# A change to a kernel

A Trainium2 kernel in Tile. Each change is traced through the code before it is run; then its result is given, and at the end why.

## The inputs

From the reference program:

~~~python
kernel_name = 'mk_sandwich_d1_jaxref_r4_0ae248'
_drawn_inputs = setup_inputs
def setup_inputs(seed: int=0):
    np.random.seed(seed)
    _w = jnp.asarray
    def _L0_attn_setup():
        import jax, jax.numpy as jnp
        import numpy as np
        B, S, D = (4, 512, 256)
        H, K = (16, 64)
        EPS = 0.001
        key = jax.random.key(seed)
        ks = jax.random.split(key, 11)
        s = 0.02
        return {'x': jax.random.normal(ks[0], (B, S, D), jnp.float32), 'Wq': jax.random.normal(ks[1], (D, H, K), jnp.float32) * s, 'bq': jnp.zeros((H, K), jnp.float32), 'Wk': jax.random.normal(ks[2], (D, H, K), jnp.float32) * s, 'bk': jnp.zeros((H, K), jnp.float32), 'Wv': jax.random.normal(ks[3], (D, H, K), jnp.float32) * s, 'bv': jnp.zeros((H, K), jnp.float32), 'Wo': jax.random.normal(ks[4], (H, K, D), jnp.float32) * s, 'bo': jnp.zeros((D,), jnp.float32), 'gamma': jnp.ones((D,), jnp.float32), 'beta': jnp.zeros((D,), jnp.float32)}
    _L0_attn_in = _L0_attn_setup()
    def _L0_ffn_setup():
        import jax, jax.numpy as jnp
        import numpy as np
        DIM = 256
        HIDDEN = 768
        SCALE = 1.0 / 127.0
        def _dequant(w_int, dtype):
            return w_int.astype(dtype) * jnp.asarray(SCALE, dtype)
        key = jax.random.key(seed)
        k_x, k_g, k_u, k_d = jax.random.split(key, 4)
        x = jax.random.normal(k_x, (4, 512, DIM), dtype=jnp.float32)
        w_gate = jax.random.randint(k_g, (HIDDEN, DIM), -127, 128, dtype=jnp.int32)
        w_up = jax.random.randint(k_u, (HIDDEN, DIM), -127, 128, dtype=jnp.int32)
        w_down = jax.random.randint(k_d, (DIM, HIDDEN), -127, 128, dtype=jnp.int32)
        return {'x': x, 'w_gate': w_gate, 'w_up': w_up, 'w_down': w_down}
    _L0_ffn_in = _L0_ffn_setup()
    _d = {'L0_attn_x': _L0_attn_in['x'], 'L0_attn_Wq': _L0_attn_in['Wq'], 'L0_attn_bq': _L0_attn_in['bq'], 'L0_attn_Wk': _L0_attn_in['Wk'], 'L0_attn_bk': _L0_attn_in['bk'], 'L0_attn_Wv': _L0_attn_in['Wv'], 'L0_attn_bv': _L0_attn_in['bv'], 'L0_attn_Wo': _L0_attn_in['Wo'], 'L0_attn_bo': _L0_attn_in['bo'], 'L0_attn_gamma': _L0_attn_in['gamma'], 'L0_attn_beta': _L0_attn_in['beta'], 'L0_ffn_w_gate': _L0_ffn_in['w_gate'], 'L0_ffn_w_up': _L0_ffn_in['w_up'], 'L0_ffn_w_down': _L0_ffn_in['w_down']}
    _x0 = _d['L0_attn_x']
    _d['L0_attn_x'] = jax.random.normal(jax.random.fold_in(jax.random.key(seed), 1), (2, 2048, 256), dtype=_x0.dtype)
    del _x0
    return _d
def setup_inputs(seed=0):
    import zlib
    import numpy as np
    out = dict(_drawn_inputs(seed))
    spreads = {'L0_attn_bq': (0.0, 0.8),
     'L0_attn_bk': (0.0, 2.0),
     'L0_attn_bv': (0.0, 0.349),
     'L0_attn_bo': (0.0, 0.1),
     'L0_attn_gamma': (1.0, 0.2),
     'L0_attn_beta': (0.0, 0.1)}
    factors = {'L0_attn_Wq': 8.0, 'L0_attn_Wk': 8.0, 'L0_attn_Wv': 8.0}
    for name, (base, spread) in spreads.items():
        noise = np.random.default_rng([zlib.crc32(name.encode()), seed]).standard_normal(out[name].shape)
        drawn = base * np.exp(spread * noise) if base else spread * noise
        out[name] = jnp.asarray(drawn.astype(out[name].dtype))
    for name, factor in factors.items():
        out[name] = (out[name] * factor).astype(out[name].dtype)
    return out
~~~

## The kernel

This version passes the check below. Parts that the changes do not touch are left out, as marked.

~~~python
from contextlib import ExitStack
import concourse.bass as bass
import concourse.tile as tile
from concourse import mybir
from concourse.masks import make_identity
from concourse._compat import with_exitstack
F32 = mybir.dt.float32
F32R = mybir.dt.float32r
I32 = mybir.dt.int32
AF = mybir.ActivationFunctionType
ALU = mybir.AluOpType
AX = mybir.AxisListType
PSUM = bass.MemoryType.PSUM
P = 128
# ... lines 15 to 38 left out
):
    nc = tc.nc
    B, S, D = x.shape
    H, K = Wq.shape[1:]
    HID = w_gate.shape[0]
# ... lines 44 to 46 left out
    QB = 512
    NQ = S // QB
    QT = QB // P
    HC = HID // P
    TB = 512
# ... lines 52 to 55 left out
    const = ctx.enter_context(tc.tile_pool(name="const", bufs=1))
# ... lines 57 to 60 left out
    ones = const.tile([P, K], F32, name="ones")
    nc.vector.memset(ones, 1.0)
# ... lines 63 to 67 left out
    wd_dram = dram.tile([P, 2, HC, D], F32, name="wd_dram")
# ... lines 69 to 71 left out
    def f32(t):
        return t.bitcast(F32)
    def ln_stats(src_tiles, mv, t0):
        for i, s in enumerate(src_tiles):
# ... lines 76 to 107 left out
    sp = ctx.enter_context(tc.tile_pool(name="sp", bufs=2))
    hd = ctx.enter_context(tc.tile_pool(name="hd", bufs=1))
    ps_m = ctx.enter_context(tc.tile_pool(name="ps_m", bufs=2, space=PSUM))
    def bank():
        return ps_m.tile([P, 512], F32, tag="m", name="misc")
# ... lines 113 to 125 left out
    wo, accs, raws, ctxs = {}, {}, {}, {}
    def split(dst, src):
        nc.scalar.copy(dst[:, 0], src)
        nc.vector.tensor_tensor(dst[:, 1], src, f32(dst[:, 0]), ALU.subtract)
    def sum_item(u):
        ps = bank()
        a = accs.pop(u)
        for e in range(2):
            nc.tensor.matmul(
                ps[e * K : (e + 1) * K, :], ones, a[:, e, :], start=True, stop=True
# ... lines 136 to 139 left out
        cx = op.tile([P, QB], F32, tag="cx", name="cx")
        nc.vector.tensor_tensor(cx, ps, raws.pop(u), ALU.mult)
        t = op.tile([P, 2, QB], F32R, tag="cs", name="cs")
        split(t, cx)
        ctxs[u] = t
    def wo_item(u, half):
# ... lines 146 to 148 left out
        ps = bank().rearrange("p (q d) -> p q d", q=2)
        for i in range(2):
            s = slice((2 * half + i) * P, (2 * half + i + 1) * P)
            for n, (ci, wi) in enumerate(((0, 0), (0, 1), (1, 0))):
# ... lines 153 to 155 left out
        t0 = TT * c + 2 * half
        a = acc[:, t0 : t0 + 2, :]
        nc.vector.tensor_tensor(a, ps, a if p else rows(bo_bc, 2), ALU.add)
        if p == NP - 1:
            nc.sync.dma_start(
                out=attn_dram[b, c, :, 2 * half : 2 * half + 2, :],
                in_=a,
            )
        if half == 1:
            ctxs.pop(u)
    def wide(name):
        return hd.tile([P, 2, 512], F32, tag="ht", name=name)
    def head_jobs(b, j):
        c, half = j // 2, j % 2
        t0 = 2 * half
# ... lines 171 to 206 left out
        def j5():
            ps = bank()
# ... lines 209 to 223 left out
    def prep_jobs():
        jobs = []
        def piece(w, dst, o, i0):
# ... lines 227 to 230 left out
            ps = bank()
# ... lines 232 to 240 left out
        for w, dst, no, ni in (
            (w_gate, wg_dram, HC, DC),
            (w_up, wu_dram, HC, DC),
            (w_down, wd_dram, DC, HC),
# ... lines 245 to 260 left out
    last = units[-1]
    with ExitStack() as actx:
        bw = actx.enter_context(tc.tile_pool(name="bw", bufs=1))
# ... lines 264 to 267 left out
        ptp = actx.enter_context(tc.tile_pool(name="ptp", bufs=7))
# ... lines 269 to 276 left out
        wqk, wv, T1, QA, QBt, V, nm, pts, pvs, qn = ({} for _ in range(10))
        def raw_w():
            return wp.tile([P, 512], F32, tag="raw", name="raw_w", bufs=1)
        def load_wqk(b, p):
            r = raw_w().rearrange("p (i c n) -> p i c n", i=2, c=DC)
            for i, w in enumerate((Wq, Wk)):
# ... lines 283 to 323 left out
        def x_item(c, dc, t):
            ps = bank()
# ... lines 326 to 330 left out
            nc.scalar.copy(xh[:, dc, s], ps)
            nc.vector.tensor_tensor(xl[:, dc, s], ps, f32(xh[:, dc, s]), ALU.subtract)
        def proj(w, i, c):
            ps = bank()
# ... lines 335 to 343 left out
        def nat(ps, bias, q=""):
# ... lines 345 to 347 left out
            nc.vector.scalar_tensor_tensor(l, ps, bias, f32(h), ALU.add, ALU.subtract)
# ... lines 349 to 360 left out
        def q_proj(b, p, c):
            h, qn[b, p, c] = nat(proj(wqk[b, p], 0, c), bq_sb[:, p : p + 1], "q")
            a = qp.tile([P, 2, QB], F32R, tag="QA", name="QA", bufs=3)
# ... lines 364 to 366 left out
        def q_item(b, p, c):
            t = qp.tile([K + 1, 2, QB], F32R, tag="QB", name="QB")
            by_head(t[0:K], qn.pop((b, p, c)))
            QBt[b, p, c] = t
        def v_item(b, pg, vi):
# ... lines 372 to 375 left out
            ps = bank().rearrange("p (t n) -> p t n", t=2)
# ... lines 377 to 412 left out
        def m_item(u):
            n8 = sp.tile([P, 2 * QT], F32, tag="n8", name="n8")
            nc.vector.tensor_reduce(
                n8, nm.pop(u).rearrange("p e q c -> p (e q) c"), AX.X, ALU.min
            )
            for e in range(2):
                ps = bank()
# ... lines 420 to 422 left out
                nc.scalar.copy(QBt[u][K : K + 1, e, :], ps[0:1, :])
        def scores(u, kt, e):
            b, p, c = u
            if e == 0:
                pts[u, kt] = ptp.tile([P, 2, QB], F32, tag="pt", name="pt")
            pt = pts[u, kt]
            j = kt // 4
            s = slice((kt % 4) * P, (kt % 4 + 1) * P)
            ps = ps_t.tile([P, QB], F32, tag="t", name="t")
# ... lines 432 to 436 left out
            if kt == 1:
                accs[u] = sp.tile([P, 2, QB], F32, tag="acc", name="accs")
                nc.gpsimd.tensor_tensor(accs[u], pts[u, 0], pt, ALU.add)
            elif kt > 1:
                nc.gpsimd.tensor_tensor(accs[u], accs[u], pt, ALU.add)
        def pv(u, kt):
            b, p, c = u
            if kt == 0:
                pvs[u] = ps_pv.tile([P, QB], F32, tag="pv", name="pv")
            pt = pts.pop((u, kt))
# ... lines 447 to 456 left out
            if kt == NT - 1:
                raws[u] = op.tile([P, QB], F32, tag="raw", name="raw")
                nc.scalar.copy(raws[u], pvs.pop(u))
        prep = prep_jobs()
        def items(g):
# ... lines 462 to 480 left out
            if b == 0 and 2 <= g and prep:
                put(11, prep.pop(0))
# ... lines 483 to 526 left out
            if npair % 2 == 0:
# ... lines 528 to 530 left out
                for j, s in enumerate(vsteps[c]):
# ... lines 532 to 582 left out
        for g, u in enumerate(units):
            run_unit(g, u)
        for k in range(NT - GR, NT):
            pv(last, k)
    fs = ctx.enter_context(tc.tile_pool(name="fs", bufs=2))
# ... lines 588 to 594 left out
        t = fs.tile([P, 2, DC, TB], F32R, tag="xT", name="xT")
        nc.sync.dma_start(out=f32(t), in_=xT_dram[b, c])
        xTs[ch] = t
        t = fs.tile([P, TT, D], F32, tag="x1", name="x1")
        nc.sync.dma_start(out=t, in_=x1_dram[b, c])
        x1s[ch] = t
    def gate_up(ch, hc):
        xT = xTs[ch]
        gp = ps_g.tile([P, TB], F32, tag="g", name="gp")
        up = ps_g.tile([P, TB], F32, tag="u", name="up")
        for ps, w in ((gp, fwt[0]), (up, fwt[1])):
            n = 0
            for dc in range(DC):
                for wi, xi in ((0, 0), (0, 1), (1, 0)):
                    nc.tensor.matmul(
                        ps,
                        w[:, wi, dc, hc * P : (hc + 1) * P],
# ... lines 612 to 620 left out
        hf = fs.tile([P, TB], F32, tag="hf", name="hf")
        nc.vector.scalar_tensor_tensor(hf, up, WSCALE * WSCALE, gs, ALU.mult, ALU.mult)
        t = fh.tile([P, 2, TB], F32R, tag="hT", name="hT")
        nc.scalar.copy(t[:, 0], hf)
        nc.gpsimd.tensor_tensor(t[:, 1], hf, f32(t[:, 0]), ALU.subtract)
        hTs[ch, hc] = t
    def down(ch, g):
        b, c = chunks[ch]
        fp = ps_f.tile([P, 2, D], F32, tag="f", name="fp")
        for i in range(2):
            s = slice((2 * g + i) * P, (2 * g + i + 1) * P)
            n = 0
            for hc in range(HC):
                for hi, wi in ((0, 0), (0, 1), (1, 0)):
                    nc.tensor.matmul(
                        fp[:, i, :],
                        hTs[ch, hc][:, hi, s],
                        fwt[2 + hc // 2][:, wi, hc % 2, :],
                        start=n == 0,
                        stop=n == 3 * HC - 1,
# ... lines 641 to 643 left out
    def finish(ch, gs, late):
# ... lines 645 to 650 left out
        def f1():
# ... lines 652 to 654 left out
            for k, g in enumerate(gs):
# ... lines 656 to 659 left out
                eng = nc.vector if late else nc.gpsimd
                eng.tensor_tensor(o, o, x1s[ch][:, 2 * g : 2 * g + 2, :], ALU.add)
                eng = nc.sync if late else nc.gpsimd
                eng.dma_start(out=x_like(out, b, c)[:, 2 * g : 2 * g + 2, :], in_=o)
        return [f0, f1]
    rest = [lambda: sum_item(last), None, lambda: wo_item(last, 0), lambda: wo_item(last, 1)]
# ... lines 666 to 671 left out
    for ch in range(len(chunks)):
        for hc in range(HC):
            gate_up(ch, hc)
            if hc == 2 and 0 < ch < end:
                ffn_load(ch + 1)
            if rest:
                job = rest.pop(0)
                if job:
                    job()
            if ch > 0 and hc == 1:
# ... lines 682 to 684 left out
            if ch > 0 and hc == 1:
                late.pop(0)()
            if ch > 0 and hc == 3:
                late.pop(0)()
# ... lines 689 to 712 left out
):
    nc = tc.nc
    B, S, D = x.shape
    H, K = Wq.shape[1:]
    HID = w_gate.shape[0]
# ... lines 718 to 720 left out
    QB = 512
    NQ = S // QB
    QT = QB // P
    HC = HID // P
    TB = 512
# ... lines 726 to 729 left out
    const = ctx.enter_context(tc.tile_pool(name="const", bufs=1))
# ... lines 731 to 735 left out
    ones = const.tile([P, K], F32, name="ones")
    nc.vector.memset(ones, 1.0)
# ... lines 738 to 742 left out
    wd_dram = dram.tile([P, HC, D], F32, name="wd_dram")
# ... lines 744 to 748 left out
    NW = 2 * HC * DC // 2 + DC * HC // 2
# ... lines 750 to 752 left out
    def f32(t):
        return t.bitcast(F32)
    def ln_stats(src_tiles, mv, t0):
        for i, s in enumerate(src_tiles):
# ... lines 757 to 762 left out
    def rstd_steps(rs, nb, mv, n, eps, eng=None, bank=None, by=""):
        eng = eng or nc.vector
        def temp(k, name, dtype=F32):
            if bank is not None and name not in ("ng", "ny"):
                return bank[:, k * n : (k + 1) * n]
            return small["pool"].tile([P, n], dtype, tag=f"{name}{n}{by}", name=name, bufs=2)
        by = by if bank is not None else ""
        v = temp(0, "nv")
        eng.tensor_scalar(v, mv[:, :, 1], eps, None, ALU.add)
        g = temp(1, "ng", I32)
        eng.tensor_scalar(g, v.bitcast(I32), -0.5, 1597463007.0, ALU.mult, ALU.add)
        def stt(out, a, s, b, op0):
            if eng is nc.vector:
                eng.scalar_tensor_tensor(out, a, s, b, op0, ALU.mult)
            else:
                eng.tensor_scalar(a, a, s, None, op0)
                eng.tensor_tensor(out, a, b, ALU.mult)
        h = temp(2, "nh")
        eng.tensor_scalar(h, v, -0.5, None, ALU.mult)
        y = g.bitcast(F32)
        for i in range(3):
            t = temp(3, "nt")
            eng.tensor_tensor(t, h, y, ALU.mult)
            t2 = temp(4, "nu")
            eng.tensor_tensor(t2, t, y, ALU.mult)
            d = rs if i == 2 else temp(5, "ny")
            stt(d, t2, 1.5, y, ALU.add)
            y = d
            if i == 0:
                yield
        stt(nb, mv[:, :, 0], -1.0, rs, ALU.mult)
    def ln_apply(dst, src, rstd, nbias):
        nc.scalar.activation(dst, src, AF.Identity, bias=nbias, scale=rstd)
    def x_like(ap, b, c):
        return ap[b, c * TB : (c + 1) * TB, :].rearrange("(t p) d -> p t d", p=P)
    def x_chunk(b, c):
        return x_like(x, b, c)
    def rows(ap, n):
        return ap.unsqueeze(1).to_broadcast([P, n, D])
    aw = ctx.enter_context(tc.tile_pool(name="aw", bufs=1))
    kp = ctx.enter_context(tc.tile_pool(name="kp", bufs=6))
    op = ctx.enter_context(tc.tile_pool(name="op", bufs=1))
    sp = ctx.enter_context(tc.tile_pool(name="sp", bufs=2))
    hd = ctx.enter_context(tc.tile_pool(name="hd", bufs=1))
    banks = {}
    def bank():
        return banks["pool"].tile([P, 512], F32, tag="g", name="misc")
    def double():
        return banks["t"].tile([P, 2, 512], F32, tag="t", name="t")
    gamma_bc = aw.tile([P, D], F32, name="gamma_bc")
    nc.gpsimd.dma_start(out=gamma_bc, in_=gamma.partition_broadcast(P))
    beta_bc = aw.tile([P, D], F32, name="beta_bc")
    nc.gpsimd.dma_start(out=beta_bc, in_=beta.partition_broadcast(P))
    bq_sb = aw.tile([P, NP], F32, name="bq_sb")
    nc.gpsimd.dma_start(out=bq_sb, in_=bq.rearrange("(g t) k -> (t k) g", t=2))
    bk_sb = aw.tile([P, NP], F32, name="bk_sb")
    nc.gpsimd.dma_start(out=bk_sb, in_=bk.rearrange("(g t) k -> (t k) g", t=2))
    bo_bc = aw.tile([P, D], F32, name="bo_bc")
    nc.gpsimd.dma_start(out=bo_bc, in_=bo.partition_broadcast(P))
    xh = aw.tile([P, DC, S], F32R, tag="xh", name="xh")
    xl = aw.tile([P, DC, S], F32R, tag="xl", name="xl")
    acc = aw.tile([P, NT, D], F32, name="acc")
    wo, accs, pvs, raws, ctxs, sums, invs = ({} for _ in range(7))
    def split(dst, src):
        nc.scalar.copy(dst[:, 0], src)
# ... lines 828 to 837 stand in the diff
            for i in range(QT):
                nc.sync.dma_start(
                    out=few[:, e, i : i + 1],
                    in_=row[e * K : e * K + 1, i * P : (i + 1) * P].rearrange(
                        "o (q n) -> o q n", n=1
                    ),
                )
        sums[u] = few
    def first_part(u):
        r = raws[u] = op.tile([P, QB], F32, tag="rr", name="rr")
        nc.scalar.copy(r, pvs.pop(u)[:, 0, :])
# ... lines 849 to 858 stand in the diff
        f = op.tile([P, QB], F32, tag="cf", name="cf")
        nc.vector.tensor_tensor(f, pvs.pop(u)[:, 0, :], raws.pop(u), ALU.add)
        yield
        t = op.tile([P, 2, QB], F32R, tag="cs", name="cs", bufs=2)
        nc.scalar.copy(t[:, 0], f)
        nc.gpsimd.tensor_tensor(t[:, 1], f, f32(t[:, 0]), ALU.subtract)
        ctxs[u] = t
    def inv_item(u):
        t = op.tile([P, 2, QT], F32, tag="rc", name="rc")
        nc.vector.reciprocal(t, sums.pop(u))
        invs[u] = t
    def look(u):
        nc.gpsimd.tensor_tensor(inverse, inverse, invs[u], ALU.add)
    def wo_half(u, n, both=None):
        b, p, c = u
        t, w, inv = ctxs[u], wo[b, p], invs[u]
        ps = [both[:, e, :] if both is not None else end_bank() for e in range(2)]
        for i in range(2):
            s = slice((2 * n + i) * P, (2 * n + i + 1) * P)
            for k, (ci, wi) in enumerate(((0, 0), (0, 1), (1, 0))):
                for e in range(2):
                    nc.tensor.matmul(
                        ps[e][:, i * D : (i + 1) * D],
                        t[half(e), ci, s],
                        w[half(e), wi, :],
                        start=k == 0,
                        stop=k == 2,
                    )
        for e in range(2):
            for i in range(2):
                q = 2 * n + i
                a = acc[:, TT * c + q, :]
                nc.vector.scalar_tensor_tensor(
                    a, ps[e][:, i * D : (i + 1) * D], inv[:, e, q : q + 1], a, ALU.mult, ALU.add
                )
        if n == 1:
            ctxs.pop(u)
            if p == NP - 1 and (b == 0 or c == 0):
                nc.sync.dma_start(
                    out=attn_dram[b, c], in_=acc[:, TT * c : TT * (c + 1), :]
                )
    def head_job(b, c, eng=None):
        def norm(dst, src, eps):
            mv = st.tile([P, TT, 2], F32, tag="mvh", name="mvh")
            ln_stats([src[:, i, :] for i in range(TT)], mv, 0)
            rs = st.tile([P, TT], F32, tag="rsh", name="rsh")
            nb = st.tile([P, TT], F32, tag="nbh", name="nbh")
            ln_rstd(rs, nb, mv, TT, eps, eng)
            yield "R"
            for i in range(TT):
                ln_apply(dst[:, i, :], src[:, i, :], rs[:, i : i + 1], nb[:, i : i + 1])
        def tile(tag, name):
            return hd.tile([P, TT, D], F32, tag=tag, name=name)
        x0 = tile("hx", "hx")
        nc.sync.dma_start(out=x0, in_=x_chunk(b, c))
        y = tile("hy", "hy")
        nc.sync.dma_start(out=y, in_=attn_dram[b, c])
        yield "R"
        yield from norm(y, y, ATTN_EPS)
        nc.gpsimd.tensor_tensor(y, y, rows(gamma_bc, TT), ALU.mult)
# ... lines 919 to 928 left out
        ps = double()
# ... lines 930 to 940 left out
    def prep_jobs():
        jobs = []
        def piece(k, w, dst, o, i0):
# ... lines 944 to 947 left out
            nc.scalar.copy(f, src)
# ... lines 949 to 954 left out
            nc.scalar.copy(hi, ps[:, : 2 * P])
            nc.vector.tensor_tensor(t[:, 1, :], ps[:, : 2 * P], f32(hi), ALU.subtract)
# ... lines 957 to 963 left out
        for w, dst, no, ni in (
            (w_gate, wg_dram, HC, DC),
            (w_up, wu_dram, HC, DC),
            (w_down, wd_dram, DC, HC),
# ... lines 968 to 996 left out
    def own_job(ch):
        b, c = chunks[ch]
        y = own_y(ch)
        def norm(dst, src, eps, *then):
# ... lines 1001 to 1010 left out
            for n in range(0, TT, 2):
# ... lines 1012 to 1014 left out
                for out, t, op in then:
                    eng = nc.gpsimd
                    o = out[:, n : n + 2, :]
                    eng.tensor_tensor(o, o, t[:, n : n + 2, :], op)
# ... lines 1019 to 1034 left out
    last = units[-1]
    EV = mybir.EngineType
    def drain(job):
        for _ in job:
            pass
    with ExitStack() as actx:
        bw = actx.enter_context(tc.tile_pool(name="bw", bufs=1))
# ... lines 1042 to 1044 left out
        ptp = actx.enter_context(tc.tile_pool(name="ptp", bufs=10))
# ... lines 1046 to 1050 left out
        wqk, wv, KT, QN, shift, V, nm, pts, two = ({} for _ in range(9))
# ... lines 1052 to 1056 left out
        def load_w(i, b, p, raw=None):
# ... lines 1058 to 1064 left out
            nc.scalar.copy(t[:, 0], r)
            nc.gpsimd.tensor_tensor(t[:, 1], r, f32(t[:, 0]), ALU.subtract)
            wqk[i, b, p] = t
        def load_wv(b, pg, raw=None):
# ... lines 1069 to 1080 left out
            nc.scalar.copy(t[:, 0], r)
            nc.gpsimd.tensor_tensor(t[:, 1], r, f32(t[:, 0]), ALU.subtract)
            wv[b, pg] = t, bias
        def load_wo(b, p):
# ... lines 1085 to 1090 left out
            nc.scalar.copy(t[:, 0], r)
            nc.gpsimd.tensor_tensor(t[:, 1], r, f32(t[:, 0]), ALU.subtract)
# ... lines 1093 to 1120 left out
        def x_item(c, t):
# ... lines 1122 to 1128 left out
            nc.scalar.copy(xh[:, :, s], ps)
            nc.vector.tensor_tensor(xl[:, :, s], ps, f32(xh[:, :, s]), ALU.subtract)
# ... lines 1131 to 1142 left out
        def projs(*what):
            ps = place()
            done = []
            for k, (i, b, p, c) in enumerate(what):
# ... lines 1147 to 1154 left out
                if i == 0:
                    t = QN[b, p, c] = qp.tile([P, 2, QB], F32R, tag="QN", name="QN")
                else:
                    t = KT[b, p, c] = kp.tile([P, 2, TB], F32R, tag="T1", name="KT")
                done.append((t, ps[:, k, :], (bq_sb, bk_sb)[i][:, p : p + 1]))
            for t, o, bias in done:
                nc.scalar.activation(t[:, 0], o, AF.Identity, bias=bias)
                nc.vector.scalar_tensor_tensor(
                    t[:, 1], o, bias, f32(t[:, 0]), ALU.add, ALU.subtract
                )
        def v_tile(b, pg, vi, early=False):
            t = V[b, pg, vi] = vp.tile([P, 4, 4 * K], F32, tag="v", name="v")
            w, bias = wv[b, pg]
            ps = place().rearrange("p a (t n) -> p (a t) n", t=2)
            for j in range(4):
                s = slice((4 * vi + j) * P, (4 * vi + j + 1) * P)
                n = 0
                for dc in range(DC):
                    for xx, wi in ((xh, 0), (xh, 1), (xl, 0)):
                        nc.tensor.matmul(
                            ps[:, j, :], xx[:, dc, s], w[:, wi, dc, :],
                            start=n == 0, stop=n == 5,
                        )
                        n += 1
            bias = bias.unsqueeze(1).to_broadcast([P, 4, 4 * K])
            if early:
                nc.scalar.copy(t, ps)
                nc.gpsimd.tensor_tensor(t, t, bias, ALU.add)
            else:
                nc.vector.tensor_tensor(t, ps, bias, ALU.add)
        def max_pair(u, i):
            b, p, c = u
            if i == 0:
                nm[u] = sp.tile([P, 2, QT, 4], F32, tag="nm", name="nm")
            kc, qt = i // QT, i % QT
            s = xdouble()
            for e in range(2):
                nc.tensor.matmul(
                    s[:, e, :],
                    QN[u][half(e), 0, qt * P : (qt + 1) * P],
                    KT[b, p, kc][half(e), 0, :],
                    start=True,
                    stop=True,
                )
            nc.vector.tensor_reduce(nm[u][:, :, qt, kc : kc + 1], s, AX.X, ALU.max, negate=True)
        def shift_job(u):
            n1 = bw.tile([P, 1], F32, tag="n1", name="n1", bufs=2)
            nc.vector.tensor_reduce(
                n1, nm.pop(u).rearrange("p e q c -> p (e q c)"), AX.X, ALU.min
            )
            row = bw.tile([1, P + 2], F32, tag="row", name="row")
            nc.sync.dma_start(
                out=row[:, :P].rearrange("o (q n) -> o q n", n=1),
                in_=n1,
            )
            yield
            one = row[:, P : P + 1]
            nc.vector.tensor_reduce(one, row[:, :P], AX.X, ALU.min)
            nc.scalar.activation(
                row[:, :P],
                one.to_broadcast([1, P]),
                AF.Identity,
                bias=headroom[0:1, :],
# ... lines 1218 to 1224 stand in the diff
            k, q = KT[b, p, kt // 4], QN[u]
            s = slice((kt % 4) * P, (kt % 4 + 1) * P)
            ps = double()
            for n, (ki, qi) in enumerate(((0, 0), (0, 1), (1, 0))):
                for e in range(2):
                    h = half(e)
                    nc.tensor.matmul(
                        ps[:, e, :], k[h, ki, s], q[h, qi, :], start=n == 0, stop=n == 2
                    )
            nc.scalar.activation(pt, ps, AF.Exp, scale=QSCALE, bias=shift[u])
        def add_up(u, j):
            p4 = [pts[u, 4 * j + i] for i in range(4)]
            def add(a, b=None):
                nc.gpsimd.tensor_tensor(accs[u], accs[u] if b is None else b, a, ALU.add)
            def dma_add(t):
                nc.gpsimd.dma_start(out=two[u], in_=t, accum_op=ALU.add)
            if j == 0:
                two[u] = bw.tile([P, 2, QB], F32, tag="two", name="two", bufs=2)
                nc.sync.dma_start(out=two[u], in_=p4[0])
                accs[u] = sp.tile([P, 2, QB], F32, tag="acc", name="accs")
                add(p4[2], p4[3])
# ... lines 1246 to 1256 stand in the diff
            dma_add(p4[0])
            for a in p4[2 if j == 1 else 1 :]:
                add(a)
            if j == 3:
                add(two.pop(u))
            yield from ()
        def pv(u, kt):
            b, p, c = u
            if kt % 4 == 0:
                pvs[u] = xdouble()
            pt = pts.pop((u, kt))
            v = V[b, p // 2, kt // 4]
            for e in range(2):
                n = (p % 2) * 2 * K + e * K
                nc.tensor.matmul(
                    pvs[u][half(e), 0, :],
                    v[:, kt % 4, n : n + K],
                    pt[:, e, :],
                    start=kt % 4 == 0,
                    stop=kt % 4 == 3,
                )
        prep = prep_jobs()
        def items(g):
            b, p, c = units[g]
            at = {}
            def put(j, kind, f, *a, late=False):
                at.setdefault((j, kind), []).append((late, lambda: f(*a)))
            def now(j, f, *a):
                def job():
                    f(*a)
                    yield from ()
                put(j, "F", job)
            left = len(units) - g
            if p == 0:
                put(1, "R", next_acc, b, c)
            if b == 0 and p and (c != 2 or p == 1) and prep:
                put(1, "R", lambda: prep.pop(0), late=True)
            if b == 1 and 4 * p + c in (5, 10, 17, 22):
                put(1, "R", head_job, 0, (5, 10, 17, 22).index(4 * p + c), nc.gpsimd, late=True)
            if left == 3:
                put(3, "R", load_ffn, 0)
            if left == 2:
                put(1, "R", load_ffn, 1)
                put(3, "R", load_ffn, 2)
            if left == 1:
                put(1, "R", load_ffn, 3)
            if left == 2:
                put(3, "R", ahead, late=True)
            if b == 0 and p == 0:
                put(1, "R", x_stats_item, 1, c, late=True)
            want = [(0, *units[g + 2])] if left > 2 else []
            nb, npair = (b, p + 1) if p + 1 < NP else (b + 1, 0)
            if nb < B:
                if c == 3:
                    now(0, projs, (1, nb, npair, 2))
                want += [
                    (1, nb, npair, i)
                    for i in {1: (0,) if nb == b else (), 2: (1,) if nb == b else (0, 1), 3: (3,)}.get(c, ())
                ]
# ... lines 1316 to 1338 left out
        def begin():
# ... lines 1340 to 1352 left out
            def rstd(c, n, eng=None):
                k = slice(c * TT, (c + n) * TT)
                ln_rstd(rsx[0][:, k], nbx[0][:, k], mvx[0][:, k, :], n * TT, LN_EPS, eng)
# ... lines 1356 to 1360 left out
            drain(ws[0])
            x_norm(0, 0, xs[0])
            drain(ws[1])
# ... lines 1364 to 1379 left out
            drain(ws[2])
# ... lines 1381 to 1393 left out
            maxima(14, 16)
            job = shift_job(first)
            next(job)
            v_tile(0, 0, 2, True)
            maxima(0, 2, units[1])
            drain(job)
            v_tile(0, 0, 3, True)
            maxima(2, 4, units[1])
            drain(load_wo(0, 0))
        ahead_job = own_job(OWN)
        def ahead():
            for _ in ahead_job:
                yield "R"
        cs = []
        running = []
        def advance(kind, late=None):
            todo = [r for r in running if late is None or r[1] == late]
            left = [r for r in running if r not in todo]
            running.clear()
            running.extend(left)
            for n, after, j in sorted(todo, key=lambda x: x[1]):
                go = n in (kind, None)
                if go:
                    n = next(j, "end")
                if n != "end":
                    running.append((n, after, j))
        def run_unit(g, u):
            at = items(g)
            ahead, then = (units + [None, None])[g + 1 : g + 3]
            behind = units[g - 1] if g else None
            for j in range(4):
                for i in range(4):
                    if j < 3 and ahead:
                        max_pair(ahead, 4 * (j + 1) + i)
                    if j == 3 and then:
                        max_pair(then, i)
                    scores(u, 4 * j + i)
                if j == 2 and ahead:
                    moving = shift_job(ahead)
                    next(moving)
                if j == 3 and ahead:
                    drain(moving)
                if j == 0 and cs:
                    drain(cs.pop())
                if j == 3 and behind:
                    inv_item(behind)
                    wo_half(behind, 0, xdouble())
                    wo_half(behind, 1, double())
                adding = add_up(u, j)
                if j % 2:
                    running.extend(("R", late, f()) for late, f in at.get((j, "R"), []))
                    advance("R", False)
                running.extend(("F", late, f()) for late, f in at.get((j, "F"), []))
                if j < 3:
                    placed[0] = False
                    advance("F")
                    placed[0] = True
                next(adding, None)
                if j == 3 and behind:
# ... lines 1453 to 1458 stand in the diff
                    first_part(u)
                elif j < 3:
                    next_part(u)
                    if j == 1 and behind:
                        sum_job(behind)
                else:
# ... lines 1465 to 1472 stand in the diff
                run_unit(g, u)
            for n, late, j in running:
                if not late:
                    drain(j)
    banks.pop("t")
    ps_c = ctx.enter_context(tc.tile_pool(name="ps_c", bufs=1, space=PSUM))
    banks["chain"] = ps_c.tile([P, 512], F32, name="chain")
    fs = ctx.enter_context(tc.tile_pool(name="fs", bufs=2))
    small["pool"] = ctx.enter_context(tc.tile_pool(name="fst", bufs=2))
    fh = ctx.enter_context(tc.tile_pool(name="fh", bufs=11))
    ps_g = ctx.enter_context(tc.tile_pool(name="ps_g", bufs=2, space=PSUM))
    ps_f = ctx.enter_context(tc.tile_pool(name="ps_f", bufs=3, space=PSUM))
    banks["pool"] = ps_g
    xTs, hTs, fps = {}, {}, {}
    def x_tile(ch):
        t = fs.tile([P, 2, DC, TB], F32R, tag="xT", name="xT")
        xTs[ch] = [t[:, 0], t[:, 1]]
        return t
    def ffn_load(ch):
        if ch >= OWN:
            return
        b, c = chunks[ch]
        if ch:
            nc.sync.dma_start(out=f32(x_tile(ch)), in_=xT_dram[b, c])
        else:
            xTs[0] = [x0T[0], x0T[1]]
        t = fs.tile([P, TT, D], F32, tag="x1", name="x1")
        nc.sync.dma_start(out=t, in_=x1_dram[b, c])
        x1s[ch] = t
    def x_out(ch):
        y = own_y(ch)
        t = x_tile(ch)
        for dc in range(DC):
            ps = bank()
            for i in range(TT):
                nc.tensor.transpose(
                    ps[:, i * P : (i + 1) * P], y[:, i, dc * P : (dc + 1) * P], ident
                )
            split(t[:, :, dc, :], ps)
            yield
    def gate_up(ch, hc):
        gp = ps_g.tile([P, TB], F32, tag="g", name="gp")
        up = ps_g.tile([P, TB], F32, tag="u", name="up")
        for ps, w in ((gp, fwt[0]), (up, fwt[1])):
            n = 0
            for dc in range(DC):
                for xi in range(2):
                    nc.tensor.matmul(
                        ps,
                        w[:, dc, hc * P : (hc + 1) * P],
                        xTs[ch][xi][:, dc, :],
                        start=n == 0,
                        stop=n == 3,
                    )
                    n += 1
        sg = fs.tile([P, TB], F32, tag="sg", name="sg")
        nc.scalar.activation(sg, gp, AF.Silu, scale=WSCALE)
        hf = fs.tile([P, TB], F32, tag="hf", name="hf")
# ... lines 1531 to 1537 stand in the diff
            pool, tag = ((ps_g, "g"), (ps_g, "u"), (ps_f, "f"), (ps_f, "f"))[i]
            fps[ch, i] = pool.tile([P, TB], F32, tag=tag, name="fp")
        elif hcs[0] == 0 and i % 2 == 0:
            fps[ch, i // 2] = ps_f.tile([P, 2, D], F32, tag="f", name="fp")
        for hc in hcs:
            for n in range(2):
                nc.tensor.matmul(
                    fp_tile(ch, i),
                    hTs[ch, hc][:, n, i * P : (i + 1) * P],
                    fwt[2 + hc // 2][:, hc % 2, :],
                    start=hc == 0 and n == 0,
                    stop=hc == HC - 1 and n == 1,
                )
    def fp_tile(ch, i):
        if ch == end:
            return fps[ch, i][:, :D]
        return fps[ch, i // 2][:, i % 2, :]
    def end_stats(ch, i, mv):
        ln_stats([fp_tile(ch, i)], mv, i)
    asked, now_at = [], {"hc": 0}
    def at(hc):
        while now_at["hc"] != hc:
            yield
    def ask(mv, eps):
        r = {"mv": mv, "eps": eps}
        asked.append(r)
        return r
    def answer():
        n = TT * len(asked)
        pool, eng = small["pool"], nc.gpsimd
        assert n <= 16
        def place(name, dtype=F32):
            return pool.tile([P, 16], dtype, tag=f"{name}j", name=name, bufs=1)[:, :n]
        v, h, t, t2 = (place(name) for name in ("nv", "nh", "nt", "nu"))
        for k, r in enumerate(asked):
            eng.tensor_scalar(
                v[:, k * TT : (k + 1) * TT], r["mv"][:, :, 1], r["eps"], None, ALU.add
            )
        g = place("ng", I32)
        eng.tensor_scalar(g, v.bitcast(I32), -0.5, 1597463007.0, ALU.mult, ALU.add)
        eng.tensor_scalar(h, v, -0.5, None, ALU.mult)
        y = g.bitcast(F32)
        for i in range(3):
            eng.tensor_tensor(t, h, y, ALU.mult)
            eng.tensor_tensor(t2, t, y, ALU.mult)
            eng.tensor_scalar(t2, t2, 1.5, None, ALU.add)
            if i < 2:
                d = pool.tile([P, 16], F32, tag="nyj", name="ny")[:, :n]
            else:
                d = pool.tile([P, 16], F32, tag="rsj", name="rsj")[:, :n]
            eng.tensor_tensor(d, t2, y, ALU.mult)
            y = d
        nb = pool.tile([P, 16], F32, tag="nbj", name="nbj")[:, :n]
        for k, r in enumerate(asked):
            c = slice(k * TT, (k + 1) * TT)
            eng.tensor_scalar(v[:, c], r["mv"][:, :, 0], -1.0, None, ALU.mult)
            r["rs"], r["nb"] = y[:, c], nb[:, c]
        eng.tensor_tensor(nb, v, y, ALU.mult)
        asked.clear()
    def late_job(ch, hc):
# ... lines 1598 to 1614 left out
        yield from at(hc)
        stats(0, 0)
        for m, (dst, src, eps, then) in enumerate(norms):
            yield from at(HC - 2)
            stats(m, 2)
            r = ask(mvs[-1], eps)
            yield from at(0)
            for i in range(TT):
                ln_apply(
                    dst[:, i, :], src[:, i, :], r["rs"][:, i : i + 1], r["nb"][:, i : i + 1]
                )
                for out, t, op in then if i % 2 else ():
                    o = out[:, i - 1 : i + 1, :]
                    nc.gpsimd.tensor_tensor(o, o, t[:, i - 1 : i + 1, :], op)
                if i == hc and m < 2:
                    stats(m + 1, 0)
                yield
    def end_mv():
        return small["pool"].tile([P, TT, 2], F32, tag="mvo", name="mvo")
    def end_out(ch, i, rs, nb, eng):
        b, c = chunks[ch]
        o = fs.tile([P, 2, D], F32, tag="o", name="o")
        for k in range(2):
            s = slice(i + k, i + k + 1)
            ln_apply(o[:, k, :], fp_tile(ch, i + k), rs[:, s], nb[:, s])
        eng.tensor_tensor(o, o, x1s[ch][:, i : i + 2, :], ALU.add)
        nc.sync.dma_start(out=x_like(out, b, c)[:, i : i + 2, :], in_=o)
    def end_job(ch):
        mv, before = end_mv(), ()
        for tiles in ((0,), (1,), (2, 3), ()):
            for i in tiles:
                down(ch, i)
            for i in before:
                end_stats(ch, i, mv)
            before = tiles
            if not tiles:
                r = ask(mv, LN_EPS)
            yield
        yield from at(0)
        end_out(ch, 0, r["rs"], r["nb"], nc.gpsimd)
        yield
        end_out(ch, 2, r["rs"], r["nb"], nc.gpsimd)
    def finish(ch):
        def end(tiles, eng):
            mv = small["pool"].tile([P, TT, 2], F32, tag="mvo", name="mvo")
            n = len(tiles)
            for k, i in enumerate(tiles):
                ln_stats([fp_tile(ch, i)], mv, k)
            rs = small["pool"].tile([P, n], F32, tag=f"rse{n}", name="rse")
            nb = small["pool"].tile([P, n], F32, tag=f"nbe{n}", name="nbe")
            ln_rstd(rs, nb, mv[:, :n, :], n, LN_EPS, *chain(4), "o")
            yield
            b, c = chunks[ch]
            for k, i in enumerate(tiles):
                o = fs.tile([P, D], F32, tag="oe", name="oe")
                ln_apply(o, fp_tile(ch, i), rs[:, k : k + 1], nb[:, k : k + 1])
                eng.tensor_tensor(o, o, x1s[ch][:, i, :], ALU.add)
                nc.sync.dma_start(out=x_like(out, b, c)[:, i, :], in_=o)
        for hcs in (range(HC - 1), range(HC - 1, HC)):
            for i in range(3):
                down(ch, i, hcs)
        first = end((0, 1, 2), nc.gpsimd)
        next(first)
        down(ch, 3)
        drain(first)
# ... lines 1680 to 1691 stand in the diff
        yield
        wo_half(last, 0)
        yield
        wo_half(last, 1)
    def verdict():
        t = op.tile([P, 4], F32, tag="few", name="ok")
        nc.vector.tensor_reduce(
            t[:, 0:1], inverse.rearrange("p e q -> p (e q)"), AX.X, ALU.max
        )
        nc.vector.tensor_scalar(t[:, 0:1], t[:, 0:1], MOST, None, ALU.is_le)
        nc.vector.tensor_reduce(t[:, 1:2], wlow, AX.X, ALU.max)
        nc.vector.tensor_scalar(t[:, 1:2], t[:, 1:2], 0.0, None, ALU.is_equal)
        nc.vector.tensor_tensor(t[:, 2:3], t[:, 0:1], t[:, 1:2], ALU.mult)
        nc.sync.dma_start(out=ok_dram.rearrange("(p o) -> p o", o=1), in_=t[:, 2:3])
        row = op.tile([1, P], F32, tag="cf", name="row")
        nc.sync.dma_start(out=row, in_=ok_dram.rearrange("(o n) -> o n", o=1))
        yield
        yield
        yield
        nc.vector.tensor_reduce(t[0:1, 3:4], row, AX.X, ALU.min)
        nc.vector.tensor_copy(good, t[0:1, 3:4])
    def end_bank():
        return ps_f.tile([P, TB], F32, tag="f", name="fp")
    drain(load_ffn(4))
    slots, jobs = [], [ahead_job]
    end = len(chunks) - 1
    LATE = {2: (OWN + 1, 2), 8: (OWN + 2, 3), 14: (OWN + 3, 2)}
    with tc.manual_schedule(engines={EV.PE, EV.DVE, EV.Activation, EV.Pool}):
        ffn_load(0)
        ffn_load(1)
        for ch in range(len(chunks)):
            for hc in range(HC):
                gate_up(ch, hc)
                n = len(slots)
                if n == 0:
                    jobs.append(last_units())
                now_at["hc"] = hc
                if n == 42:
                    jobs.append(verdict())
                if n in LATE:
                    jobs.append(late_job(*LATE[n]))
                if ch > 0 and hc == 1:
                    jobs.insert(0, end_job(ch - 1))
                if hc == 2 and OWN <= ch + 1 < len(chunks):
                    jobs.insert(0, x_out(ch + 1))
                for j in list(jobs):
                    if next(j, j) is j:
                        jobs.remove(j)
                if hc == HC - 2 and asked:
                    answer()
                if hc == 2 and 0 < ch < end:
                    ffn_load(ch + 1)
                slots.append((ch, hc))
        now_at["hc"] = 0
        for j in jobs:
            drain(j)
        finish(end)
def kernel_body(tc: tile.TileContext, *args):
    nc = tc.nc
# ... lines 1751 to 1773 left out
def kernel(**inputs):
# ... lines 1775 to 1789 left out
    for i, (shape, dtype) in enumerate(_OUTS):
# ... lines 1791 to 1797 left out
~~~

## The check

Each version is built for the chip and then run in the instruction-level simulator with its race detector on. The run must end, and the outputs must be finite and agree with the reference within bounds. A version can fail by a data race, a semaphore race, a deadlock, NaN or inf, wrong values, a read of memory that it has not written, or a refusal by the build. The simulator fills memory that was never written with NaN and refuses most reads of bytes that still belong to an earlier tile. Tile gives a tile its slot at its first write; tiles of one tag take their slots in the order in which the code first writes them, while other ready work may be reordered; a deadlock over slots is found when the kernel is built.

## Change 1, to the kernel above

~~~diff
--- before.py
+++ after.py
@@ -828,10 +828,13 @@
         nc.vector.tensor_tensor(dst[:, 1], src, f32(dst[:, 0]), ALU.subtract)
     def half(e):
         return slice(e * K, (e + 1) * K)
-    def sum_up(u, ps):
-        for e in range(2):
-            nc.tensor.matmul(ps[half(e), :], ones, accs[u][:, e, :], start=True, stop=True)
-        accs.pop(u)
+    def sum_up(u, ps, more=()):
+        parts = [accs.pop(u), *more]
+        for k, a in enumerate(parts):
+            for e in range(2):
+                nc.tensor.matmul(
+                    ps[half(e), :], ones, a[:, e, :], start=k == 0, stop=k == len(parts) - 1
+                )
     def sum_rows(u, row):
         few = op.tile([P, 2, QT], F32, tag="few", name="few")
         for e in range(2):
@@ -849,10 +852,10 @@
     def next_part(u):
         r = raws[u]
         nc.vector.tensor_tensor(r, pvs.pop(u)[:, 0, :], r, ALU.add)
-    def sum_job(u):
+    def sum_job(u, more=()):
         ps = double()[:, 0, :]
-        sum_up(u, ps)
-        row = op.tile([P, QB], F32, tag="cf", name="sr")
+        sum_up(u, ps, more)
+        row = op.tile([P, QB], F32, tag="rr" if more else "cf", name="sr")
         nc.scalar.copy(row, ps)
         sum_rows(u, row)
     def cs_item(u):
@@ -1218,7 +1221,7 @@
                 scale=QSCALE,
             )
             t = shift[u] = bw.tile([P, 1], F32, tag="sh", name="sh", bufs=2)
-            nc.sync.dma_start(out=t, in_=row[:, :P].rearrange("o (q n) -> o q n", n=1))
+            nc.scalar.dma_start(out=t, in_=row[:, :P].rearrange("o (q n) -> o q n", n=1))
         def scores(u, kt):
             b, p, c = u
             pt = pts[u, kt] = ptp.tile([P, 2, QB], F32, tag="pt", name="pt")
@@ -1246,11 +1249,7 @@
                 dma_add(p4[1])
                 return
             if j == 3 and u == last:
-                yield
-                t = two.pop(u)
-                for a in p4:
-                    nc.vector.tensor_tensor(t, t, a, ALU.add)
-                add(t)
+                add(two.pop(u))
                 return
             if j == 1:
                 add(p4[1])
@@ -1453,6 +1452,7 @@
                     look(behind)
                 if j % 2:
                     advance("R", True)
+                tail = [pts[u, 4 * j + i] for i in range(4)]
                 for i in range(4):
                     pv(u, 4 * j + i)
                 if j == 0:
@@ -1465,8 +1465,8 @@
                     cs.append(cs_item(u))
                     next(cs[0])
                     if u == last:
+                        sum_job(last, tail)
                         drain(cs.pop())
-                    drain(adding)
         with tc.manual_schedule(engines={EV.PE, EV.DVE, EV.Activation, EV.Pool}):
             begin()
             for g, u in enumerate(units):
@@ -1531,7 +1531,8 @@
         nc.vector.scalar_tensor_tensor(hf, up, WSCALE * WSCALE, sg, ALU.mult, ALU.mult)
         t = fh.tile([P, 2, TB], F32R, tag="hT", name="hT")
         nc.scalar.copy(t[:, 0], hf)
-        nc.gpsimd.tensor_tensor(t[:, 1], hf, f32(t[:, 0]), ALU.subtract)
+        eng = nc.vector if hc == HC - 1 else nc.gpsimd
+        eng.tensor_tensor(t[:, 1], hf, f32(t[:, 0]), ALU.subtract)
         hTs[ch, hc] = t
     def down(ch, i, hcs=range(HC)):
         if hcs[0] == 0 and ch == end:
@@ -1680,12 +1681,6 @@
         drain(end((3,), nc.vector))
     def last_units():
         yield
-        ps = bank()
-        sum_up(last, ps)
-        row = op.tile([P, QB], F32, tag="cf", name="sr")
-        nc.scalar.copy(row, ps)
-        sum_rows(last, row)
-        yield
         yield
         inv_item(last)
         look(last)
~~~

### Trace

1. Hunks in diff order.
   - `sum_up` gains `more`: a PSUM group over `len(parts)` operands per half.
   - `sum_job` gains `more`. Its row takes tag "rr" instead of "cf" when `more` is non-empty.
   - `shift_job`: the `shift[u]` DMA moves from the sync queue to the scalar queue (tag "sh", 2 slots).
   - `add_up`: the last unit's j=3 branch is reduced to `add(two.pop(u))`, with no yield.
   - `run_unit`: `tail` is taken before `pv`; `sum_job(last, tail)` is inserted; `drain(adding)` is removed.
   - `gate_up`: the low part for hc = HC-1 moves from Pool to DVE.
   - `last_units`: the sum block and one yield are removed.

2. `sum_up` without `more`: `parts` has one entry, k=0 gives start and stop both true, and `accs.pop(u)` happens first instead of last. This is the old pair of matmuls. With `tail` there are five entries, so each half runs k=0 start, k=1..3 neither, k=4 stop. The issue order is k0e0, k0e1, k1e0, and so on to k4e1.

3. Two groups are open at once in the one bank of `ps = double()[:, 0, :]`. Does the second start clear the first group's bits? `half(0)` is partitions 0-63 and `half(1)` is 64-127. The Trainium skill's PSUM page states that a first matmul clears bits over the bank times the 32-partition quadrants it writes, and that groups in different quadrants of one bank are independent. Half 0 uses quadrants 0-1 and half 1 uses 2-3, so k0e1 clears nothing of k0e0. Each output is 512 fp32, or 2 KiB, which is one bank.

4. Operands: `ones` is F32 [128, 64]; `a[:, e, :]` is F32 [128, 512], both for `accs` and for `pt` ("pt", F32). Stationary and moving match in dtype and the output has 64 rows. All 128 partitions of `ps` are written before `nc.scalar.copy(row, ps)`, so no NaN is read there.

5. Does the sum still count all sixteen tiles once for the last unit?
   - j=0: `two` = p0, p1 added by DMA, `accs` = p3 + p2.
   - j=1: `accs` takes p1, p2, p3; `two` takes p0.
   - j=2: `two` takes p0; `accs` takes p1, p2, p3.
   - j=3: `accs` takes `two`, and PE adds the four tail tiles.

   That makes 4 + 4 + 4 + 4, each once. The old branch added p4 into `two` and then `two` into `accs`, so the mathematical total is equal; only rounding order differs.

6. Is `accs[last]` complete when PE reads it? `add_up` stays a generator because `yield from ()` remains at its end. `next(adding, None)` runs it to the `return`, so the Pool add is emitted before the `pv` loop and well before `sum_job`. The Pool read of `two` follows its accumulating DMAs in program order; Tile records that dependency and generates the waits. For other units no yield precedes the end either, so one `next` finishes them and the lost `drain(adding)` dropped nothing.

7. `tail = [pts[u, 4 * j + i] ...]` is evaluated at every j, after that j's four `scores` set those keys and before `pv` pops them. At j=0 the keys are 0..3; at j=3 they are 12..15. No KeyError arises. Only the last unit's j=3 list adds accesses, which extend four of ten "pt" slots at a point where no later unit writes a "pt" tile. No slot wait can land on them.

8. Tag "rr" has one slot (`op` has bufs=1). Could the new row deadlock against `raws[last]`? That tile's last reader is `nc.vector.tensor_tensor(f, pvs.pop(u)[:, 0, :], raws.pop(u), ALU.add)`, emitted by `next(cs[0])` just before `sum_job`. The ACT copy then waits for a DVE instruction that needs only PE's `pv` output, r, and the "cf" slot. The prior "cf" holder is the `sr` row of `behind`, from j=1, whose readers are earlier DMAs. Under tag "cf" the new row would have met `f`, still unread by the second part of `cs_item`; the "rr" choice avoids that. Shapes match at [128, 512] F32.

9. "few" also has one slot. `sum_job(behind)` fills it at j=1 and `inv_item(behind)` reads it at j=3, ahead of `scores`' later partners and of `sum_job(last, ...)`. So `sum_rows(last, row)` has a finite wait. Its tile lives in `op`, which outlives `actx`, and `inv_item(last)` pops `sums[last]` afterwards. "rc" is rewritten by that call only after `wo_half(behind, ...)` and `look(behind)` in program order.

10. `double()` for the last sum: "t" slots are released by the exps of `scores` and by `wo_half(behind, 1, double())`'s DVE reads, all emitted earlier. The slot count is in unprinted lines, but every previous holder has its readers ahead in the code, so any count of at least one suffices. `banks.pop("t")` comes after; the copy of `ps` sits inside the block.

11. Cross-engine order at the end: PE's sum waits for Pool's add; Pool's add waits for its DMAs; ACT's row copy waits for PE; ACT's `t[:, 0]` copy follows; Pool's subtract follows that. Every wait points backwards in program order, which `manual_schedule` keeps for these four engines. No cycle.

12. Scalar-queue DMA: it reads `row[:, :P]`, written just before by `nc.scalar.activation`. Issue order on ACT would not prove completion, but Tile counts sequencers and engines as separate processors and generates the wait from the data dependency. Next, the slots: `shift[g+1]` takes the slot of g-1, whose exps were emitted in unit g-1. The wait for `row` goes back through DVE's reduce to a sync DMA begun at j=2, which waits only for the earlier "row" users. The DMA page allows plain copies from ACT as HWDGE, and 128 four-byte runs stay far under 65,535. The readers, the exps with `bias=shift[u]`, wait on the DMA's completion as before. Blocking ACT here costs time only.

13. `gate_up`, hc = HC-1: the DVE subtract has SBUF operands all starting at partition 0, and `split` already shows DVE writing an F32R low part. It waits for ACT's copy into `t[:, 0]`, which waits for `hf` from DVE's preceding instruction and for an "hT" slot out of 11. `setup_inputs` fixes HIDDEN at 768, so HC = 6. At (ch, 5) the twelfth tile needs `hTs[ch-1, 0]` free. `end_job(ch-1)` begins at hc=1 and issues `down` 0, 1, then 2 and 3 at hc 1, 2, 3. Those PE reads precede slot (ch, 5). Do they themselves need a DVE instruction after the new subtract? They write "f" slots released by `end_out` at hc 0 and 1, ahead of them. The chain ends behind the subtract. The first chunk has no `down` before it and only 6 of 11 slots in use.

14. `last_units` now yields at n=0 and n=1, does `inv_item` and `look` at n=2, then `wo_half` 0 at n=3 and 1 at n=4. Needed then: `ctxs[last]`, set by `drain(cs.pop())` after `sum_job`; `invs[last]`, set at n=2; `sums[last]`, now set before the loop. `end_bank` takes two of three "f" slots per half, freed by DVE, and `end_job(0)` starts only at ch 1. `verdict` reuses "few" at n=42, long after the reciprocal, and `look(last)` still precedes it. `late_job` starts at n=14, later than both halves.

15. Weighing: no step left a fault. The riskiest new access is the reuse of the single "rr" slot beside the live "cf" tile, closed by `next(cs[0])` standing before `sum_job(last, tail)`; next comes the interleaved accumulation, closed by `half(e)` falling on separate quadrants. Remaining doubt lies in the unprinted pool sizes and in the DMA now held in ACT's fixed order. The forecast is that the version passes.

Verdict before the run: it passes the check (chance of passing: 88 in 100).

### Result

The version passed the check.

## Why change 1 passed

A near version deadlocked:

~~~text
DeadlockException: Deadlock detected!
Tile x1_25464 (needed by I-25465, InstDMACopy from kernel.py::1500) is waiting for a slot of tag 'x1' (without tag= or offset=, a tile's tag is its name) of pool 'fs' (bufs=2); all of that tag's slots are held by x1_25120, x1_25124.
Tile xT_25753 (needed by I-25754, InstDMACopy from kernel.py::1496) is waiting for a slot of tag 'xT' (without tag= or offset=, a tile's tag is its name) of pool 'fs' (bufs=2); all of that tag's slots are held by xT_25122, xT_25462.
Tile sr_25075 (needed by I-25076, InstTensorCopy from kernel.py::859) is waiting for a slot of tag 'cf' of pool 'op' (bufs=1); all of that tag's slots are held by cf_25062.
[cut]
~~~

From that version to this one:

~~~diff
--- before.py
+++ after.py
@@ -856,5 +856,5 @@
         ps = double()[:, 0, :]
         sum_up(u, ps, more)
-        row = op.tile([P, QB], F32, tag="cf", name="sr")
+        row = op.tile([P, QB], F32, tag="rr" if more else "cf", name="sr")
         nc.scalar.copy(row, ps)
         sum_rows(u, row)
@@ -1222,5 +1222,5 @@
             )
             t = shift[u] = bw.tile([P, 1], F32, tag="sh", name="sh", bufs=2)
-            nc.sync.dma_start(out=t, in_=row[:, :P].rearrange("o (q n) -> o q n", n=1))
+            nc.scalar.dma_start(out=t, in_=row[:, :P].rearrange("o (q n) -> o q n", n=1))
         def scores(u, kt):
             b, p, c = u
~~~

The easiest place to break was `sum_job(last, tail)`, which stands between the two parts of `cs_item(last)`. `next(cs[0])` writes `f` in tag "cf" of `op` (bufs=1). Its readers, `nc.scalar.copy(t[:, 0], f)` and the Pool subtract, come only with `drain(cs.pop())`, after `sum_job`.

A row in "cf" makes the copy `nc.scalar.copy(row, ps)` wait for `f`'s slot. `manual_schedule` names Activation, so the copy that would help free it stands behind in ACT's fixed order. The near version had that line, and its message names the pair: `sr_25075` waits for "cf", held by `cf_25062`. The x1 and xT entries are likely downstream; the list is cut.

Here `tag="rr" if more else "cf"` sends the row to the other single slot. Its holder `raws[last]` has its last reader in the DVE add that `next(cs[0])` already emitted, so the wait points backwards. For other units `more` is empty, and "cf" is safe because `drain(cs.pop())` at j == 0 precedes `sum_job(behind)` at j == 1.

The rule, from the code and the message: in a one-slot tag under fixed order, the holder's reads on the engine of the next first write must stand before that write. The `nc.scalar.dma_start` move also separates the two versions; its own effect is not run.

On a chip. No chip run of this version is shown, and a pass in the simulator leaves that open.

The trace in hindsight. Step 8 decided it, naming the near version's fault: "`f`, still unread by the second part of `cs_item`".

False:
- Step 12, "which waits only for the earlier "row" users": that DMA has `in_=n1`, so it also waits for DVE's reduce of `nm`. Harmless, as the reduce is emitted earlier.
- Step 13, "released by `end_out` at hc 0 and 1, ahead of them": `jobs.insert(0, ...)` puts the new `down` 0 before the older `end_out(ch, 2, ...)` at hc 1. Three "f" slots cover it.
- Step 14, "`late_job` starts at n=14": `LATE` has keys 2, 8 and 14, so the first starts before the halves at n=3 and 4.

Step 10 rests on left-out pool lines. The pass settles the pool-size and ACT-queue doubts for the build and simulator.

To carry over. When a call is inserted between the two parts of a split job under a manual schedule, check each one-slot tag it writes on an engine that `manual_schedule` names: no reader of the current holder may stand behind the new write on the same engine.
